# A change to a kernel

A Trainium2 kernel in raw Bass. Each change is traced through the code before it is run; then its result is given, and at the end why.

## The inputs

From the reference program:

~~~python
kernel_name = 'mk_decoder_postln_d1_seqx_r4_506d6e'
~~~

The reference program's inputs, by name, type and shape:

~~~text
x: float32 [32, 128, 256]
ctx_1024: float32 [32, 128, 256]
L0_attn_W_xproj: float32 [96, 256]
L0_attn_W_dt: float32 [256, 64]
L0_attn_b_dt: float32 [256]
L0_attn_A_log: float32 [256, 16]
L0_xattn_Wq: float32 [256, 256]
L0_xattn_Wk: float32 [256, 256]
L0_xattn_Wv: float32 [256, 256]
L0_xattn_Wo: float32 [256, 256]
L0_xattn_ln_gamma: float32 [256]
L0_xattn_ln_beta: float32 [256]
L0_ffn_Wg: float32 [256, 8]
L0_ffn_W1: float32 [8, 256, 1024]
L0_ffn_b1: float32 [8, 1024]
L0_ffn_W2: float32 [8, 1024, 256]
L0_ffn_b2: float32 [8, 256]
~~~

## The kernel

This version passes the check below. Parts that the changes do not touch are left out, as marked.

~~~python
from contextlib import ExitStack
import numpy as np
import concourse.bass as bass
from concourse import mybir
F32 = mybir.dt.float32
BF16 = mybir.dt.bfloat16
F32R = mybir.dt.float32r
I32 = mybir.dt.int32
ALU = mybir.AluOpType
ACT = mybir.ActivationFunctionType
AX = mybir.AxisListType
ds = bass.ds
P = 128
BATCH, SEQ, D = 32, 128, 256
T = BATCH * SEQ
KH = D // P
NT = T // P
NS, R = 16, 64
HEADS, DK = 16, 16
EXPERTS, FF = 8, 1024
TOPK = min(max(int(T * 2 / EXPERTS), 1), T)
EPS = 1e-5
ROW = D + EXPERTS
# ... lines 24 to 39 left out
class Scope:
    def __init__(self, nc, ctx, tag):
        self.nc, self.ctx, self.tag = nc, ctx, tag
    def sb(self, name, shape, dt=F32):
        return self.ctx.enter_context(self.nc.sbuf_tensor(f"{self.tag}_{name}", shape, dt))
    def ps(self, name, shape, dt=F32):
        return self.ctx.enter_context(self.nc.psum_tensor(f"{self.tag}_{name}_ps", shape, dt))
    def sem(self, name):
        return self.ctx.enter_context(self.nc.semaphore(f"{self.tag}_{name}"))
def scan_phase(nc, x1, ident, xT_dram, w_proj_dram, w_bc_dram, w_dt_dram, b_dt_dram, a_log_dram, sel_dram):
    with ExitStack() as ctx:
# ... lines 51 to 113 left out
        turned = s.sem("turned")
# ... lines 115 to 120 left out
        with nc.Block() as block:
            @block.sync
            def _(sp):
                sp.dma_start(w_proj[:], w_proj_dram).then_inc(const_loaded, 16)
                sp.dma_start(w_bc[:], w_bc_dram).then_inc(const_loaded, 16)
                sp.dma_start(xT[0][:], xT_dram[:, :, 0:GT]).then_inc(x_loaded[0], 16)
                sp.dma_start(w_dt[:], w_dt_dram).then_inc(const_loaded, 16)
                sp.dma_start(b_dt[:], b_dt_dram).then_inc(const_loaded, 16)
                sp.dma_start(a_log[:], a_log_dram).then_inc(const_loaded, 16)
                sp.dma_start(sel[:], sel_dram).then_inc(const_loaded, 16)
                sp.dma_start(ident[0][:], ident[1]).then_inc(const_loaded, 16)
                sp.dma_start(xT[1][:], xT_dram[:, :, GT:2 * GT]).then_inc(x_loaded[1], 16)
                with sp.Fori(1, GROUPS // 2) as i:
                    for par in range(2):
                        g = 2 * i + par
                        sp.wait_ge(y_started, g - 1)
                        sp.wait_ge(dx_ready, g - 1)
                        sp.dma_start(xT[par][:], xT_dram[:, :, ds(g * GT, GT)]).then_inc(x_loaded[par], 16)
            @block.tensor
            def _(pe):
# ... lines 141 to 233 left out
            def _(act):
# ... lines 235 to 325 left out
            def _(dve):
# ... lines 327 to 406 left out
            def _(pool):
                def step_sizes(i, par, first=False):
# ... lines 409 to 413 left out
                    pool.tensor_tensor(delta[par][:].rearrange("p k b t -> p k (b t)"), z_log[:], z_pos[:], ALU.add).then_inc(delta_ready, 1)
                def outputs(q, n):
# ... lines 416 to 418 left out
                    pool.tensor_tensor(hc[:, n % RING, :, :], state[:, n % RING, :, :],
                                       c_sb[:, n % RING, :].unsqueeze(1).broadcast_to([P, KH, GT]), ALU.mult).then_inc(hc_ready, 1)
# ... lines 421 to 438 left out
class Seq:
    def __init__(self, pair, offset):
        self.pair, self.offset = pair, offset
        self.parity = offset % 2
        self.half = pair + offset // 2
        self.b = 2 * pair + offset
    def plus(self, n):
        return Seq(self.pair, self.offset + n)
def since(eng, sem, count):
# ... lines 448 to 454 stand in the diff
        w_kv = s.sb("w_kv", [P, KH, 2 * D])
        w_o = s.sb("w_o", [P, KH, D])
        w_g = s.sb("w_g", [P, KH, EXPERTS])
        norm = s.sb("norm", [P, 2, KH])
        even_odd = s.sb("even_odd", [P, 2])
        affine = s.sb("affine", [P, 2, 2, KH])
        pick = s.sb("pick", [P, HEADS, P], BF16)
# ... lines 462 to 464 left out
        ctxT = [s.sb(f"ctxT{i}", [P, KH, P]) for i in range(2)]
# ... lines 466 to 522 left out
            step(Seq(0, NT + 1), "D")
        with nc.Block() as block:
            @block.sync
            def _(sp):
# ... lines 527 to 532 stand in the diff
                def spread_queries(q):
                    sp.wait_ge(m["qk_ready"], q.b + 1)
                    for j in range(4):
                        rows = slice(32 * j, 32 * j + 32)
                        sp.dma_start(qz[q.parity][rows, :, 2 * j:2 * j + 2, :], qT[q.parity][rows]).then_inc(qz_moved[q.parity], 16)
                def store(q):
                    sp.wait_ge(m["gate_ready"], q.b + 1)
                    sp.dma_start(table_dram[ds(q.b * SEQ, SEQ), :], row[q.parity][:]).then_inc(row_stored[q.parity], 16)
                    sp.dma_start(acc_dram[ds(q.b * SEQ, SEQ), :], row[q.parity][:, 0:D]).then_inc(row_stored[q.parity], 16)
                def step(q, stages):
                    if "A" in stages:
                        load_ctx(q.plus(1))
                    if "D" in stages:
                        store(q.plus(-2))
                    if "A" in stages:
                        spread_queries(q.plus(1))
                sp.wait_ge(m["set_up"], 7)
                passes(sp, step)
                for r in row_stored:
                    sp.wait_ge(r, 32 * (NT // 2))
            @block.gpsimd
            def _(pool):
                for i in range(2):
                    pool.memset(v1[i][:], 1.0).then_inc(m["set_up"], 1)
                    pool.memset(qz[i][:], 0.0).then_inc(m["set_up"], 1)
                pool.memset(eps[:], EPS).then_inc(m["set_up"], 1)
                pool.memset(neg_top[:], 0.0).then_inc(m["set_up"], 1)
                pool.tensor_copy(ident_bf[:], ident[:]).then_inc(m["set_up"], 1)
                def copy_x1(q):
                    since(pool, m["x1_turned"], q.b - 1)
                    pool.tensor_copy(x1b[q.parity][:], x1[:, ds(GB + q.b, 1), :].rearrange("p o d -> p (o d)")).then_inc(m["x1b_ready"], 1)
                def round_qk(q):
                    pool.wait_ge(m["qk_ready"], q.b + 1)
                    pool.sem_inc(m["qk_seen"], 1)
                    pool.tensor_copy(kb[:], kT[q.parity][:])
                    pool.tensor_copy(qb[:], qT[q.parity][:]).then_inc(m["qkb_ready"], 1)
                def step(q, stages):
                    if "X" in stages:
                        copy_x1(q.plus(2))
                    if "A" in stages:
                        round_qk(q.plus(1))
                copy_x1(Seq(0, 0))
                passes(pool, step)
            @block.tensor
            def _(pe):
# ... lines 578 to 713 left out
            def _(act):
# ... lines 715 to 773 left out
            def _(dve):
# ... lines 775 to 794 left out
                def negate(q):
                    dve.wait_ge(m["top_done"], 4 * (q.b + 1))
                    dve.tensor_scalar(neg_top[:, :, 0:4], top[:].rearrange("p (j h) -> p j h", h=4), -1.0, None, ALU.mult).then_inc(m["neg_ready"], 1)
                def divide(q):
# ... lines 799 to 802 left out
                    dve.tensor_tensor(mix[:], pv[:, :, 0:DK], inv_sum[:].unsqueeze(2).broadcast_to([P, HEADS, DK]),
                                      ALU.mult).then_inc(m["mix_ready"], 1)
                def residual(q):
                    dve.wait_ge(m["o_ready"], q.b + 1)
                    dve.tensor_tensor(res[:], o_ps[:, D:2 * D], x1[:, ds(GB + q.b, 1), :].rearrange("p o d -> p (o d)"),
                                      ALU.add).then_inc(m["res_ready"], 1)
# ... lines 809 to 811 left out
                def normalise(q):
                    dve.wait_ge(m["o_rstd_ready"], q.b + 1)
                    since(dve, row_stored[q.parity], 32 * q.half)
                    dve.tensor_scalar(row[q.parity][:, 0:D], res[:], o_mean[:, 0:1], o_rstd[:, 0:1], ALU.subtract,
                                      ALU.mult).then_inc(m["x2_ready"], 1)
                def sigmoid(q):
                    dve.wait_ge(m["g_exp_ready"], q.b + 1)
                    dve.tensor_scalar(g_den[:], g_exp[:], 1.0, None, ALU.add).then_inc(m["g_den_ready"], 1)
                    dve.wait_ge(m["g_den_ready"], q.b + 1)
                    dve.reciprocal(row[q.parity][:, D:D + EXPERTS], g_den[:])
                    dve.reciprocal(gate_all[:, q.parity, :, ds(q.half, 1)].rearrange("p e o -> p (e o)"), g_den[:]).then_inc(m["gate_ready"], 1)
# ... lines 823 to 842 left out
                        residual(p)
                dve.wait_ge(m["const_loaded"], 16 * consts)
                for i in range(2):
                    for e in range(2):
# ... lines 847 to 872 stand in the diff
        equal = s.sb("equal", [P, J])
        ones = s.sb("ones", [P, J])
        cum = s.sb("cum", [P, J])
        room = s.sb("room", [P, 1])
        start = s.sb("start", [P, 1])
        taken = s.sb("taken", [P, J])
        chosen = s.sb("chosen", [P, J])
        cum2 = s.sb("cum2", [P, J])
        start2 = s.sb("start2", [P, 1])
        slot = s.sb("slot", [P, J])
# ... lines 883 to 889 stand in the diff
        tiles = s.sb("tiles", [P, EXPERTS, 2, LO])
        token = s.sb("token", [HI, EXPERTS, LO], I32)
        gate_ps = s.ps("gate", [P, J])
# ... lines 893 to 899 stand in the diff
        totalled = s.sem("totalled")
        stepped = s.sem("stepped")
        chain = s.sem("chain")
        stage = s.sem("stage")
# ... lines 904 to 908 left out
        hi_ready = s.sem("hi_ready")
        lo_ready = s.sem("lo_ready")
        list_ready = s.sem("list_ready")
        token_ready = s.sem("token_ready")
        list_stored = s.sem("list_stored")
# ... lines 914 to 922 stand in the diff
            @block.tensor
            def _(pe):
# ... lines 925 to 934 stand in the diff
                pe.matmul(count_ps[:, 1:2], before[:], cum[:, J - 1:J], start=True, stop=True).then_inc(starts_ready, 1)
                pe.wait_ge(stage, 8)
                pe.matmul(count_ps[:, 2:3], before[:], cum2[:, J - 1:J], start=True, stop=True).then_inc(starts2_ready, 1)
                pe.wait_ge(stage, 13)
                for h in range(2):
                    for par in range(2):
# ... lines 941 to 949 stand in the diff
                            last = pe.matmul(list_ps[:, e, :], hi_hot[:, col, :], lo_val[:, col, :, :],
                                             start=(par == 0 and c == 0), stop=(par == 1 and c == CH - 1))
# ... lines 952 to 978 stand in the diff
                dve.tensor_scalar(room[:], count_ps[:, 0:1], -1.0, float(TOPK), ALU.mult, ALU.add)
                dve.tensor_copy(start[:], count_ps[:, 1:2]).then_inc(stage, 1)
                dve.wait_ge(stage, 5)
                dve.tensor_scalar(taken[:], cum[:], start[:, 0:1], room[:, 0:1], ALU.add, ALU.is_le).then_inc(stage, 1)
                dve.wait_ge(stage, 6)
# ... lines 984 to 990 stand in the diff
                dve.wait_ge(stage, 9)
                dve.scalar_tensor_tensor(slot[:], cum2[:], start2[:, 0:1], chosen[:], ALU.add, ALU.mult).then_inc(stage, 1)
                dve.wait_ge(stage, 10)
                dve.tensor_scalar(slot_i[:], slot[:], -1.0, None, ALU.add).then_inc(stage, 1)
                dve.wait_ge(stage, 11)
                dve.tensor_scalar(part_i[:, 0, :], slot_i[:], 5, None, ALU.arith_shift_right)
                dve.tensor_scalar(part_i[:, 1, :], slot_i[:], LO - 1, None, ALU.bitwise_and).then_inc(stage, 1)
                dve.wait_ge(stage, 12)
                dve.tensor_copy(part_f[:], part_i[:]).then_inc(stage, 1)
# ... lines 1000 to 1020 stand in the diff
        self.pair, self.number = pair + number // 4, number % 4
        self.parity = self.number // 2
        self.part = self.number % 2
        self.expert = 2 * self.pair + self.parity
# ... lines 1025 to 1049 stand in the diff
        gate = [s.sb(f"gate{i}", [P, ST]) for i in range(2)]
        x_hi = [s.sb(f"x_hi{i}", [P, KH, W], F32R) for i in range(2)]
        x_lo = [s.sb(f"x_lo{i}", [P, KH, W], F32R) for i in range(2)]
        hid = s.sb("hid", [P, 2, W])
        hid_hi = s.sb("hid_hi", [P, RING_H, W], F32R)
        hid_lo = s.sb("hid_lo", [P, RING_H, W], F32R)
        rows = [s.sb(f"rows{i}", [P, HS, D]) for i in range(2)]
        h_ps = [s.ps(f"h{i}", [P, W]) for i in range(2)]
# ... lines 1058 to 1065 stand in the diff
        scattered = [s.sem(f"scattered{i}") for i in range(2)]
        lst_ready = s.sem("lst_ready")
        gate_ready = s.sem("gate_ready")
# ... lines 1069 to 1077 stand in the diff
        hid_ready = s.sem("hid_ready")
        hid_used = s.sem("hid_used")
        biased = s.sem("biased")
# ... lines 1081 to 1091 stand in the diff
                half(Half(0, n))
            with eng.Fori(1, PAIRS - 1) as i:
                for n in range(4):
                    half(Half(i, n))
# ... lines 1096 to 1098 left out
        def has_next_expert(h):
            return not (isinstance(h.pair, int) and h.pair == PAIRS - 1 and h.parity == 1)
        with nc.Block() as block:
            @block.sync
            def _(sp):
# ... lines 1104 to 1113 stand in the diff
                    if not first:
                        sp.wait_ge(rows_ready, ST * (e - 1))
                    sp.dma_start(b2[par][:], b2_dram[ds(e, 1)].broadcast_to([P, D])).then_inc(b2_loaded[par], 16)
                load(0, 0, first=True)
                load(0, 1, first=True)
                with sp.Fori(1, PAIRS) as i:
                    load(i, 0)
                    load(i, 1)
            @block.gpsimd
            def _(pool):
                def gather(pair, par, first=False):
                    e = 2 * pair + par
                    if not first:
                        for part in range(2):
                            pool.wait_ge(scattered[part], 16 * HS * (e - 1))
                        pool.wait_ge(turned, 4 * (e - 1))
                        pool.wait_ge(gate_ready, e - 1)
                    pool.tensor_copy(lst[par][:], lists[:, ds(e, 1), :].rearrange("p o s -> p (o s)")).then_inc(lst_ready, 1)
# ... lines 1132 to 1137 left out
                def scatter(h):
                    for t in range(HS):
# ... lines 1140 to 1145 left out
                        pool.indirect_dma_start(out=acc_dram, out_offset=bass.IndirectOffsetOnAxis(ap=lst[h.parity][:, n:n + 1], axis=0),
                                                in_=rows[h.part][:, t, :], in_offset=None, compute_op=ALU.add
                                                ).then_inc(scattered[h.part], 16)
# ... lines 1149 to 1165 left out
            def _(pe):
# ... lines 1167 to 1173 left out
                def turn(h, k):
                    pe.wait_ge(gathered[h.parity], 16 * ST * (h.pair + 1))
# ... lines 1176 to 1178 left out
                    last.then_inc(turned, 1)
                def first(h, f):
                    if f == 0:
                        pe.wait_ge(x_ready, KH * (h.u + 1))
                        pe.wait_ge(w1_ready, PIECES * (h.expert + 1))
# ... lines 1184 to 1189 left out
                def second(h, f):
                    if f == 0:
                        pe.wait_ge(w2_ready, PIECES * (h.expert + 1))
                        since(pe, biased, 2 * h.u - 2)
                    pe.wait_ge(hid_ready, FT * h.u + f + 1)
# ... lines 1195 to 1214 left out
                turn(Half(0, 0), 1)
                halves(pe, half)
                for f in range(FT - LAG, FT):
                    second(Half(PAIRS - 1, 3), f)
# ... lines 1219 to 1229 stand in the diff
                    since(act, hid_ready, FT * h.u + f - 1)
                    act.wait_ge(h_ready, FT * h.u + f + 1)
                    act.activation(hid[:, f % 2, :], h_ps[f % 2][:], ACT.Gelu, bias=b1[h.parity][:, f:f + 1]).then_inc(gelu_done, 1)
                def round_hidden(h, f):
                    act.wait_ge(gelu_done, FT * h.u + f + 1)
                    since(act, hid_used, FT * h.u + f + 1 - RING_H)
                    act.activation(hid_hi[:, f % RING_H, :], hid[:, f % 2, :], ACT.Copy).then_inc(hid_high, 1)
                def half(h, before=True, after=True):
                    for f in range(FT):
# ... lines 1239 to 1256 stand in the diff
                                      ALU.subtract).then_inc(hid_ready, 1)
                def take_gates(h):
                    dve.wait_ge(gathered[h.parity], 16 * ST * (h.pair + 1))
                    dve.tensor_copy(gate[h.parity][:], xg[h.parity][:, :, ds(D + h.expert, 1)].rearrange("p s o -> p (s o)")).then_inc(gate_ready, 1)
                def split_rows(h, k):
                    dve.wait_ge(turned, KH * h.u + k + 1)
                    dve.tensor_copy(x_hi[h.part][:, k, :], t_ps[k][:]).then_inc(x_high, 1)
                    dve.wait_ge(x_high, KH * h.u + k + 1)
                    dve.tensor_tensor(x_lo[h.part][:, k, :], t_ps[k][:], x_hi[h.part][:, k, :].bitcast(F32), ALU.subtract).then_inc(x_ready, 1)
                def weigh(h):
                    dve.wait_ge(hid_used, FT * (h.u + 1))
                    since(dve, scattered[h.part], 16 * HS * h.expert)
                    dve.wait_ge(b2_loaded[h.parity], 16 * (h.pair + 1))
                    for b in range(2):
                        dve.tensor_tensor(rows[h.part][:, 2 * b:2 * b + 2, :], o_ps[2 * h.part + b][:].rearrange("p (t d) -> p t d", d=D),
                                          b2[h.parity][:].unsqueeze(1).broadcast_to([P, 2, D]), ALU.add).then_inc(biased, 1)
                    dve.wait_ge(gate_ready, h.expert + 1)
                    for t in range(HS):
# ... lines 1275 to 1277 left out
                        dve.tensor_scalar(rows[h.part][:, t, :], rows[h.part][:, t, :], gate[h.parity][:, n:n + 1], None,
                                          ALU.mult).then_inc(rows_ready, 1)
                def half(h, before=True, after=True):
                    for f in range(FT):
# ... lines 1282 to 1288 stand in the diff
                            if h.part == 1:
                                take_gates(h.plus(1))
# ... lines 1291 to 1298 stand in the diff
                halves(dve, half)
                weigh(Half(PAIRS - 1, 3))
def final_phase(nc, acc_dram, out_dram):
    C = 8
    CHUNKS = T // (P * C)
    with ExitStack() as ctx:
# ... lines 1305 to 1308 left out
        part = s.sb("part", [P, 4, C])
# ... lines 1310 to 1314 left out
        loaded = [s.sem(f"loaded{i}") for i in range(2)]
# ... lines 1316 to 1328 left out
        with nc.Block() as block:
            @block.sync
            def _(sp):
                def load(i, par):
                    c = 2 * i + par
                    since(sp, normed, c - 1)
                    sp.dma_start(a[par][:], acc_dram[ds(c * P * C, P * C), :].rearrange("(p t) d -> p t d", t=C)).then_inc(loaded[par], 16)
                both(sp, load)
            @block.scalar
            def _(act):
                def step(i, par):
                    c = 2 * i + par
                    act.wait_ge(moments, 3 * (c + 1))
                    act.activation(lnv[:], var[:], ACT.Ln, bias=eps[:, 0:1]).then_inc(lnv_ready, 1)
                    act.wait_ge(lnv_ready, c + 1)
                    since(act, normed, c)
                    act.activation(rstd[:], lnv[:], ACT.Exp, scale=-0.5).then_inc(rstd_ready, 1)
                    act.wait_ge(normed, c + 1)
                    act.dma_start(out_dram[ds(c * P * C, P * C), :].rearrange("(p t) d -> p t d", t=C), o[par][:]).then_inc(stored[par], 16)
                nc.scalar.preload_act_table_set("natural_log_exp_and_others")
                act.wait_ge(set_up, 1)
                both(act, step)
                for q in stored:
                    act.wait_ge(q, 16 * (CHUNKS // 2))
            @block.vector
            def _(dve):
                def step(i, par):
                    c = 2 * i + par
                    dve.wait_ge(loaded[par], 16 * (i + 1))
                    for t in range(C):
                        last = dve.bn_stats(stats[:, t, :], a[par][:, t, :])
                    last.then_inc(stats_ready, 1)
                    merge_moments(dve, stats, stats_ready, c + 1, part, mean, var, moments, c)
                    dve.wait_ge(rstd_ready, c + 1)
                    since(dve, stored[par], 16 * i)
                    for t in range(C):
                        last = dve.tensor_scalar(o[par][:, t, :], a[par][:, t, :], mean[:, t:t + 1], rstd[:, t:t + 1], ALU.subtract, ALU.mult)
                    last.then_inc(normed, 1)
                dve.memset(eps[:], EPS).then_inc(set_up, 1)
                both(dve, step)
def build(nc, xT, w_proj, w_bc, w_dt, b_dt, a_log, sel, ident_dram, ctxT, w_q, w_kv, w_o, w_g, norm, even_odd, pick,
          bits_i, bits_f, same, before, iota, place, w1, b1, w2, b2, out):
    table = nc.dram_tensor("table", (T, ROW), F32, kind="Internal").ap()
    acc = nc.dram_tensor("acc", (T, D), F32, kind="Internal").ap()
    lists = nc.dram_tensor("lists", (EXPERTS, TOPK), I32, kind="Internal").ap()
    with ExitStack() as ctx:
# ... lines 1375 to 1386 stand in the diff
           L0_ffn_W2, L0_ffn_b2):
    import ml_dtypes
    import concourse.bacc as bacc
    from concourse.bass_utils import run_bass_kernel_spmd
    def halves(a):
        return np.ascontiguousarray(a.reshape(KH, P, -1).transpose(1, 0, 2))
    x = np.asarray(x)
    w_xproj = np.asarray(L0_attn_W_xproj)
    w_bc = np.concatenate([w_xproj[R:]] * 3, axis=0)
    sel = np.zeros((96, 2 * NS, P), ml_dtypes.bfloat16)
# ... lines 1397 to 1403 stand in the diff
    place[:, 0] = np.arange(P)
    for parity in range(2):
        place[:, 1 + parity * 16:1 + (parity + 1) * 16] = 2 * np.arange(16) + parity
    head_of = np.arange(P) // DK % 2
    even_odd = np.stack([head_of == 0, head_of == 1], axis=1).astype(np.float32)
    pick = np.zeros((P, HEADS, P), ml_dtypes.bfloat16)
# ... lines 1410 to 1412 left out
    arrays = {
# ... lines 1414 to 1422 left out
        "w_q": halves(np.asarray(L0_xattn_Wq).T),
        "w_kv": halves(np.concatenate([np.asarray(L0_xattn_Wk).T, np.asarray(L0_xattn_Wv).T], axis=1)),
        "w_o": halves(np.asarray(L0_xattn_Wo).T),
        "w_g": halves(np.asarray(L0_ffn_Wg)),
# ... lines 1427 to 1434 stand in the diff
        "place": place,
        "w1": np.ascontiguousarray(np.asarray(L0_ffn_W1).reshape(EXPERTS, KH, P, FF).transpose(0, 2, 1, 3)),
        "b1": np.ascontiguousarray(np.asarray(L0_ffn_b1).reshape(EXPERTS, FF // P, P).transpose(0, 2, 1)),
        "w2": np.ascontiguousarray(np.asarray(L0_ffn_W2).reshape(EXPERTS, FF // P, P, D).transpose(0, 2, 1, 3)),
# ... lines 1439 to 1446 left out
~~~

## The check

Each version is built for the chip and then run in the instruction-level simulator with its race detector on. The run must end, and the outputs must be finite and agree with the reference within bounds. A version can fail by a data race, a semaphore race, a deadlock, NaN or inf, wrong values, a read of memory that it has not written, or a refusal by the build. The simulator fills memory that was never written with NaN and refuses most reads of bytes that still belong to an earlier tile.

## Change 1, to the kernel above

~~~diff
--- before.py
+++ after.py
@@ -448,7 +448,7 @@
     if not (isinstance(count, int) and count < 1):
         eng.wait_ge(sem, count)
 def attention_phase(nc, x1, ident, gate_all, ctxT_dram, w_q_dram, w_kv_dram, w_o_dram, w_g_dram, norm_dram,
-                    even_odd_dram, pick_dram, table_dram, acc_dram):
+                    even_odd_dram, pick_dram, table_dram, acc_dram, choice):
     with ExitStack() as ctx:
         s = Scope(nc, ctx, "attn")
         w_q = s.sb("w_q", [P, KH, D])
@@ -527,6 +527,7 @@
                 for sbuf, dram in ((w_q, w_q_dram), (w_kv, w_kv_dram), (w_o, w_o_dram), (w_g, w_g_dram),
                                    (norm, norm_dram), (even_odd, even_odd_dram), (pick, pick_dram)):
                     sp.dma_start(sbuf[:], dram).then_inc(m["const_loaded"], 16)
+                choice.load(sp)
                 def load_ctx(q):
                     since(sp, m["kv_ready"], q.b - 1)
                     sp.dma_start(ctxT[q.parity][:], ctxT_dram[:, :, ds(q.b * SEQ, SEQ)]).then_inc(ctx_loaded[q.parity], 16)
@@ -847,26 +848,70 @@
                         dve.tensor_scalar(affine[:, i, e, :], norm[:, i, :], even_odd[:, e:e + 1], None, ALU.mult).then_inc(m["affine_ready"], 1)
                 dve.wait_ge(m["set_up"], 7)
                 passes(dve, step)
-def choose_phase(nc, ident, gate_all, lists_dram, bits_i_dram, bits_f_dram, same_dram, before_dram, iota_dram, place_dram):
+class ChoiceConstants:
+    def __init__(self, s, bits_i, bits_f, same, before, iota, place):
+        self.drams = (bits_i, bits_f, same, before, iota, place)
+        self.bits_i = s.sb("bits_i", list(bits_i.shape), I32)
+        self.bits_f = s.sb("bits_f", list(bits_f.shape))
+        self.same = s.sb("same", [P, P])
+        self.before = s.sb("before", [P, P])
+        self.iota = s.sb("iota", [P, 32])
+        self.place = s.sb("place", [P, 1 + 2 * 16])
+        self.loaded = s.sem("choice_loaded")
+        self.count = 16 * len(self.drams)
+    def load(self, sp):
+        for sbuf, dram in zip((self.bits_i, self.bits_f, self.same, self.before, self.iota, self.place), self.drams):
+            sp.dma_start(sbuf[:], dram).then_inc(self.loaded, 16)
+class Weights:
+    PIECES = 8
+    PIECE = KH * FF // PIECES
+    def __init__(self, s):
+        self.w1 = s.sb("w1", [P, KH * FF])
+        self.w2 = s.sb("w2", [P, FF // P * D])
+        self.w1_hi = [s.sb(f"w1_hi{i}", [P, KH * FF], F32R) for i in range(2)]
+        self.w1_lo = [s.sb(f"w1_lo{i}", [P, KH * FF], F32R) for i in range(2)]
+        self.w2_hi = [s.sb(f"w2_hi{i}", [P, FF // P * D], F32R) for i in range(2)]
+        self.w2_lo = [s.sb(f"w2_lo{i}", [P, FF // P * D], F32R) for i in range(2)]
+        self.w1_loaded = s.sem("w1_loaded")
+        self.w2_loaded = s.sem("w2_loaded")
+        self.w_high = s.sem("w_high")
+        self.w1_ready = s.sem("w1_ready")
+        self.w2_ready = s.sem("w2_ready")
+    def piece(self, number, parity):
+        first = number < self.PIECES
+        stage, hi, lo, loaded, ready = ((self.w1, self.w1_hi, self.w1_lo, self.w1_loaded, self.w1_ready) if first else
+                                        (self.w2, self.w2_hi, self.w2_lo, self.w2_loaded, self.w2_ready))
+        c = slice(number % self.PIECES * self.PIECE, (number % self.PIECES + 1) * self.PIECE)
+        return stage[:, c], hi[parity][:, c], lo[parity][:, c], loaded, ready
+    def round(self, act, pair, parity, number):
+        stage, hi, _, loaded, _ = self.piece(number, parity)
+        act.wait_ge(loaded, 16 * (2 * pair + parity + 1))
+        act.activation(hi, stage, ACT.Copy).then_inc(self.w_high, 1)
+    def rest(self, engine, pair, parity, number):
+        stage, hi, lo, _, ready = self.piece(number, parity)
+        engine.wait_ge(self.w_high, 2 * self.PIECES * (2 * pair + parity) + number + 1)
+        engine.tensor_tensor(lo, stage, hi.bitcast(F32), ALU.subtract).then_inc(ready, 1)
+def choose_phase(nc, ident, gate_all, lists_dram, const, weights, w1_dram, w2_dram):
     CH = P // EXPERTS
     J = T // CH
-    NBITS = 30
+    ROUNDS = 15
     LO = 32
     HI = TOPK // LO
     M = 2 * P
     with ExitStack() as ctx:
         s = Scope(nc, ctx, "choose")
-        bits_i = s.sb("bits_i", [P, NBITS + 1], I32)
-        bits_f = s.sb("bits_f", [P, NBITS])
-        same = s.sb("same", [P, P])
-        before = s.sb("before", [P, P])
-        iota = s.sb("iota", [P, LO])
-        place = s.sb("place", [P, 1 + 2 * 16])
+        bits_i, bits_f, same, before, place = const.bits_i, const.bits_f, const.same, const.before, const.place
+        same_bf = s.sb("same_bf", [P, P], BF16)
+        iota_bf = s.sb("iota_bf", [P, LO], BF16)
+        tile_bf = s.sb("tile_bf", [P, 2 * CH], BF16)
         gate = s.sb("gate", [P, J])
-        hit = s.sb("hit", [P, J])
-        count = s.sb("count", [P, 1])
+        hit = s.sb("hit", [P, 3, J])
+        count = s.sb("count", [P, 3], BF16)
+        reach = s.sb("reach", [P, 3])
+        digit = s.sb("digit", [P, 1])
         limit = s.sb("limit", [P, 1], I32)
-        trial = s.sb("trial", [P, 1], I32)
+        base = s.sb("base", [P, 3], I32)
+        trial = s.sb("trial", [P, 3], I32)
         gain = s.sb("gain", [P, 1], I32)
         above = s.sb("above", [P, J])
         n_above = s.sb("n_above", [P, 1])
@@ -883,7 +928,7 @@
         slot_i = s.sb("slot_i", [P, J], I32)
         part_i = s.sb("part_i", [P, 2, J], I32)
         part_f = s.sb("part_f", [P, 2, J])
-        turned = s.sb("turned", [P, 2, M])
+        turned = s.sb("turned", [P, 2, M], BF16)
         hi_hot = s.sb("hi_hot", [P, M, HI], BF16)
         lo_hot = s.sb("lo_hot", [P, M, LO], BF16)
         lo_val = s.sb("lo_val", [P, M, 2, LO], BF16)
@@ -893,7 +938,6 @@
         count_ps = s.ps("count", [P, 4])
         turn_ps = s.ps("turn", [P, 2 * M])
         list_ps = s.ps("list", [HI, EXPERTS, 2 * LO])
-        loaded = s.sem("loaded")
         gate_turned = s.sem("gate_turned")
         started = s.sem("started")
         counted = s.sem("counted")
@@ -914,9 +958,8 @@
         with nc.Block() as block:
             @block.sync
             def _(sp):
-                for sbuf, dram in ((same, same_dram), (bits_i, bits_i_dram), (bits_f, bits_f_dram), (before, before_dram),
-                                   (iota, iota_dram), (place, place_dram)):
-                    sp.dma_start(sbuf[:], dram).then_inc(loaded, 16)
+                sp.dma_start(weights.w1[:], w1_dram[0].rearrange("p a b -> p (a b)")).then_inc(weights.w1_loaded, 16)
+                sp.dma_start(weights.w2[:], w2_dram[0].rearrange("p a b -> p (a b)")).then_inc(weights.w2_loaded, 16)
                 sp.wait_ge(token_ready, 1)
                 sp.dma_start(lists_dram.rearrange("e (h l) -> h e l", l=LO), token[:]).then_inc(list_stored, 16)
                 sp.wait_ge(list_stored, 16)
@@ -925,10 +968,11 @@
                 for par in range(2):
                     last = pe.transpose(gate_ps[:, par * P:(par + 1) * P], gate_all[:, par, :, :].rearrange("p e c -> p (e c)"), ident[:])
                 last.then_inc(gate_turned, 1)
-                pe.wait_ge(loaded, 16 * 6)
-                with pe.Fori(0, NBITS) as i:
+                pe.wait_ge(const.loaded, const.count)
+                pe.wait_ge(started, 4)
+                with pe.Fori(0, ROUNDS) as i:
                     pe.wait_ge(counted, i + 1)
-                    pe.matmul(count_ps[:, 0:1], same[:], count[:], start=True, stop=True).then_inc(totalled, 1)
+                    pe.matmul(count_ps[:, 0:3], same_bf[:], count[:], start=True, stop=True).then_inc(totalled, 1)
                 pe.wait_ge(stage, 3)
                 pe.matmul(count_ps[:, 0:1], same[:], n_above[:], start=True, stop=True).then_inc(above_summed, 1)
                 pe.wait_ge(stage, 4)
@@ -941,9 +985,9 @@
                         c = (2 * h + par) * P
                         last = pe.transpose(turn_ps[:, c:c + P], part_f[:, h, par * P:(par + 1) * P], ident[:])
                 last.then_inc(parts_turned, 1)
-                pe.wait_ge(hi_ready, 1)
-                pe.wait_ge(lo_ready, 3)
                 for e in range(EXPERTS):
+                    pe.wait_ge(hi_ready, e // 2 + 1)
+                    pe.wait_ge(lo_ready, 4 * (e // 2 + 1))
                     for par in range(2):
                         for c in range(CH):
                             col = par * P + e * CH + c
@@ -952,27 +996,43 @@
                 last.then_inc(list_ready, 1)
             @block.gpsimd
             def _(pool):
+                pool.wait_ge(const.loaded, const.count)
+                pool.tensor_copy(same_bf[:], same[:]).then_inc(started, 1)
+                pool.tensor_copy(iota_bf[:], const.iota[:]).then_inc(started, 1)
+                pool.tensor_copy(tile_bf[:], place[:, 1:1 + 2 * CH]).then_inc(started, 1)
                 pool.memset(ones[:], 1.0).then_inc(started, 1)
+                for number in range(2 * weights.PIECES):
+                    weights.rest(pool, 0, 0, number)
+            @block.scalar
+            def _(act):
+                for number in range(2 * weights.PIECES):
+                    weights.round(act, 0, 0, number)
             @block.vector
             def _(dve):
                 dve.memset(limit[:], 0)
-                dve.wait_ge(loaded, 16 * 6)
-                dve.tensor_copy(trial[:], bits_i[:, 0:1])
+                dve.wait_ge(const.loaded, const.count)
+                dve.tensor_copy(trial[:], bits_i[:, 0, :])
                 dve.wait_ge(gate_turned, 1)
                 dve.tensor_copy(gate[:], gate_ps[:]).then_inc(stepped, 1)
-                with dve.Fori(0, NBITS) as i:
-                    dve.wait_ge(stepped, i + 1)
-                    dve.tensor_scalar(hit[:], gate[:], trial[:].bitcast(F32), None, ALU.is_ge, ALU.add, accum_out=count[:]).then_inc(counted, 1)
+                with dve.Fori(0, ROUNDS) as i:
+                    dve.wait_ge(stepped, 2 * i + 1)
+                    for j in range(3):
+                        last = dve.tensor_scalar(hit[:, j, :], gate[:], trial[:, j:j + 1].bitcast(F32), None, ALU.is_ge, ALU.add,
+                                                 accum_out=count[:, j:j + 1])
+                    last.then_inc(counted, 1)
+                    dve.tensor_tensor(base[:], limit[:].broadcast_to([P, 3]), bits_i[:, ds(i + 1, 1), :].rearrange("p o b -> p (o b)"),
+                                      ALU.bitwise_or).then_inc(chain, 1)
                     dve.wait_ge(totalled, i + 1)
-                    dve.tensor_scalar(gain[:], count_ps[:, 0:1], float(TOPK), bits_f[:, ds(i, 1)], ALU.is_ge, ALU.mult).then_inc(chain, 1)
-                    dve.wait_ge(chain, 2 * i + 1)
-                    dve.tensor_tensor(limit[:], limit[:], gain[:], ALU.bitwise_or).then_inc(chain, 1)
-                    dve.wait_ge(chain, 2 * i + 2)
-                    dve.tensor_tensor(trial[:], limit[:], bits_i[:, ds(i + 1, 1)], ALU.bitwise_or).then_inc(stepped, 1)
-                dve.wait_ge(stepped, NBITS + 1)
-                dve.tensor_scalar(above[:], gate[:], trial[:].bitcast(F32), None, ALU.is_gt, ALU.add, accum_out=n_above[:]).then_inc(stage, 3)
-                dve.tensor_scalar(equal[:], gate[:], trial[:].bitcast(F32), None, ALU.is_equal).then_inc(started, 1)
-                dve.wait_ge(started, 2)
+                    dve.tensor_scalar(reach[:], count_ps[:, 0:3], float(TOPK), None, ALU.is_ge, ALU.add, accum_out=digit[:]).then_inc(chain, 1)
+                    dve.wait_ge(chain, 3 * i + 2)
+                    dve.tensor_scalar(gain[:], digit[:], bits_f[:, ds(i, 1)], None, ALU.mult).then_inc(chain, 1)
+                    dve.wait_ge(chain, 3 * i + 3)
+                    dve.tensor_tensor(trial[:], base[:], gain[:].broadcast_to([P, 3]), ALU.bitwise_or).then_inc(stepped, 1)
+                    dve.tensor_tensor(limit[:], limit[:], gain[:], ALU.bitwise_or).then_inc(stepped, 1)
+                dve.wait_ge(stepped, 2 * ROUNDS + 1)
+                dve.tensor_scalar(above[:], gate[:], trial[:, 0:1].bitcast(F32), None, ALU.is_gt, ALU.add, accum_out=n_above[:]).then_inc(stage, 3)
+                dve.tensor_scalar(equal[:], gate[:], trial[:, 0:1].bitcast(F32), None, ALU.is_equal).then_inc(started, 1)
+                dve.wait_ge(started, 5)
                 dve.tensor_tensor_scan(cum[:], ones[:], equal[:], 0.0, ALU.mult, ALU.add).then_inc(stage, 1)
                 dve.wait_ge(above_summed, 1)
                 dve.wait_ge(starts_ready, 1)
@@ -984,7 +1044,7 @@
                 dve.tensor_tensor(equal[:], equal[:], taken[:], ALU.mult).then_inc(stage, 1)
                 dve.wait_ge(stage, 7)
                 dve.tensor_tensor(chosen[:], above[:], equal[:], ALU.add).then_inc(started, 1)
-                dve.wait_ge(started, 3)
+                dve.wait_ge(started, 6)
                 dve.tensor_tensor_scan(cum2[:], ones[:], chosen[:], 0.0, ALU.mult, ALU.add).then_inc(stage, 1)
                 dve.wait_ge(starts2_ready, 1)
                 dve.tensor_copy(start2[:], count_ps[:, 2:3]).then_inc(stage, 1)
@@ -1000,21 +1060,26 @@
                 dve.wait_ge(parts_turned, 1)
                 dve.tensor_copy(turned[:].rearrange("p h m -> p (h m)"), turn_ps[:]).then_inc(turned_ready, 1)
                 dve.wait_ge(turned_ready, 1)
-                dve.tensor_tensor(lo_hot[:], turned[:, 1, :].unsqueeze(2).broadcast_to([P, M, LO]),
-                                  iota[:].unsqueeze(1).broadcast_to([P, M, LO]), ALU.is_equal).then_inc(lo_ready, 1)
-                dve.tensor_tensor(hi_hot[:], turned[:, 0, :].unsqueeze(2).broadcast_to([P, M, HI]),
-                                  iota[:].unsqueeze(1).broadcast_to([P, M, HI]), ALU.is_equal).then_inc(hi_ready, 1)
-                dve.wait_ge(lo_ready, 1)
-                dve.tensor_scalar(lo_val[:, :, 0, :], lo_hot[:], place[:, 0:1], None, ALU.mult).then_inc(lo_ready, 1)
-                for par in range(2):
-                    for e in range(EXPERTS):
-                        col = par * P + e * CH
-                        last = dve.tensor_tensor(lo_val[:, col:col + CH, 1, :], lo_hot[:, col:col + CH, :],
-                                                 place[:, 1 + par * CH:1 + (par + 1) * CH].unsqueeze(2).broadcast_to([P, CH, LO]), ALU.mult)
-                last.then_inc(lo_ready, 1)
+                by_parity = lambda t: t.rearrange("p (r m) -> p r m", r=2)
+                BLOCK = 2 * CH
+                for b in range(EXPERTS // 2):
+                    cols = slice(b * BLOCK, (b + 1) * BLOCK)
+                    for hot, n, ready in ((lo_hot, 1, lo_ready), (hi_hot, 0, hi_ready)):
+                        dve.tensor_tensor(hot[:].rearrange("p (r m) l -> p r m l", r=2)[:, :, cols, :],
+                                          by_parity(turned[:, n, :])[:, :, cols].unsqueeze(3).broadcast_to([P, 2, BLOCK, LO]),
+                                          iota_bf[:].unsqueeze(1).unsqueeze(1).broadcast_to([P, 2, BLOCK, LO]), ALU.is_equal).then_inc(ready, 1)
+                    dve.wait_ge(lo_ready, 4 * b + 1)
+                    dve.tensor_scalar(lo_val[:].rearrange("p (r m) a l -> p r m a l", r=2)[:, :, cols, 0, :],
+                                      lo_hot[:].rearrange("p (r m) l -> p r m l", r=2)[:, :, cols, :], place[:, 0:1], None, ALU.mult).then_inc(lo_ready, 1)
+                    for par in range(2):
+                        c = slice(par * P + b * BLOCK, par * P + (b + 1) * BLOCK)
+                        dve.tensor_tensor(lo_val[:, c, 1, :].rearrange("p (e c) l -> p e c l", e=2),
+                                          lo_hot[:, c, :].rearrange("p (e c) l -> p e c l", e=2),
+                                          tile_bf[:, par * CH:(par + 1) * CH].unsqueeze(1).unsqueeze(3).broadcast_to([P, 2, CH, LO]),
+                                          ALU.mult).then_inc(lo_ready, 1)
                 dve.wait_ge(list_ready, 1)
                 dve.tensor_copy(tiles[:HI].rearrange("p e a l -> p e (a l)"), list_ps[:]).then_inc(stepped, 1)
-                dve.wait_ge(stepped, NBITS + 2)
+                dve.wait_ge(stepped, 2 * ROUNDS + 2)
                 dve.scalar_tensor_tensor(token[:], tiles[:HI, :, 1, :], float(P), tiles[:HI, :, 0, :], ALU.mult, ALU.add).then_inc(token_ready, 1)
 class Half:
     def __init__(self, pair, number):
@@ -1025,25 +1090,20 @@
         self.u = 4 * self.pair + self.number
     def plus(self, n):
         return Half(self.pair, self.number + n)
-def expert_phase(nc, ident, lists_dram, table_dram, acc_dram, w1_dram, b1_dram, w2_dram, b2_dram):
+def expert_phase(nc, ident, weights, lists_dram, table_dram, acc_dram, w1_dram, b1_dram, w2_dram, b2_dram):
     FT = FF // P
     ST = TOPK // P
     HS = ST // 2
     W = HS * P
-    PIECE = KH * FF // FT
-    PIECES = FT
+    PIECES = weights.PIECES
     LAG = 2
     RING_H = 4
     with ExitStack() as ctx:
         s = Scope(nc, ctx, "expert")
         lists = s.sb("lists", [P, EXPERTS, ST], I32)
         lst = [s.sb(f"lst{i}", [P, ST], I32) for i in range(2)]
-        w1 = s.sb("w1", [P, KH * FF])
-        w2 = s.sb("w2", [P, FT * D])
-        w1_hi = [s.sb(f"w1_hi{i}", [P, KH * FF], F32R) for i in range(2)]
-        w1_lo = [s.sb(f"w1_lo{i}", [P, KH * FF], F32R) for i in range(2)]
-        w2_hi = [s.sb(f"w2_hi{i}", [P, FT * D], F32R) for i in range(2)]
-        w2_lo = [s.sb(f"w2_lo{i}", [P, FT * D], F32R) for i in range(2)]
+        w1_hi, w1_lo, w2_hi, w2_lo = weights.w1_hi, weights.w1_lo, weights.w2_hi, weights.w2_lo
+        w1_ready, w2_ready = weights.w1_ready, weights.w2_ready
         b1 = [s.sb(f"b1{i}", [P, FT]) for i in range(2)]
         b2 = [s.sb(f"b2{i}", [P, D]) for i in range(2)]
         xg = [s.sb(f"xg{i}", [P, ST, ROW]) for i in range(2)]
@@ -1058,8 +1118,6 @@
         o_ps = [s.ps(f"o{i}", [P, 2 * D]) for i in range(4)]
         t_ps = [s.ps(f"t{i}", [P, W]) for i in range(2)]
         lists_loaded = s.sem("lists_loaded")
-        w1_loaded = s.sem("w1_loaded")
-        w2_loaded = s.sem("w2_loaded")
         b1_loaded = [s.sem(f"b1_loaded{i}") for i in range(2)]
         b2_loaded = [s.sem(f"b2_loaded{i}") for i in range(2)]
         gathered = [s.sem(f"gathered{i}") for i in range(2)]
@@ -1069,9 +1127,6 @@
         turned = s.sem("turned")
         x_high = s.sem("x_high")
         x_ready = s.sem("x_ready")
-        w_high = s.sem("w_high")
-        w1_ready = s.sem("w1_ready")
-        w2_ready = s.sem("w2_ready")
         h_ready = s.sem("h_ready")
         gelu_done = s.sem("gelu_done")
         hid_high = s.sem("hid_high")
@@ -1081,11 +1136,6 @@
         rows_ready = s.sem("rows_ready")
         waited = s.sem("waited")
         PAIRS = EXPERTS // 2
-        def weight_piece(e, number, parity):
-            first = number < PIECES
-            stage, hi, lo, loaded = (w1, w1_hi, w1_lo, w1_loaded) if first else (w2, w2_hi, w2_lo, w2_loaded)
-            c = slice(number % PIECES * PIECE, (number % PIECES + 1) * PIECE)
-            return stage[:, c], hi[parity][:, c], lo[parity][:, c], loaded
         def halves(eng, half):
             half(Half(0, 0), before=False)
             for n in range(1, 4):
@@ -1104,10 +1154,11 @@
                 sp.dma_start(lists[:], lists_dram.rearrange("e (p s) -> p e s", s=ST)).then_inc(lists_loaded, 16)
                 def load(pair, par, first=False):
                     e = 2 * pair + par
-                    since(sp, w1_ready, PIECES * e)
-                    sp.dma_start(w1[:], w1_dram[ds(e, 1)].rearrange("o p a b -> (o p) (a b)")).then_inc(w1_loaded, 16)
-                    since(sp, w2_ready, PIECES * e)
-                    sp.dma_start(w2[:], w2_dram[ds(e, 1)].rearrange("o p a b -> (o p) (a b)")).then_inc(w2_loaded, 16)
+                    if not (first and par == 0):
+                        sp.wait_ge(w1_ready, PIECES * e)
+                        sp.dma_start(weights.w1[:], w1_dram[ds(e, 1)].rearrange("o p a b -> (o p) (a b)")).then_inc(weights.w1_loaded, 16)
+                        sp.wait_ge(w2_ready, PIECES * e)
+                        sp.dma_start(weights.w2[:], w2_dram[ds(e, 1)].rearrange("o p a b -> (o p) (a b)")).then_inc(weights.w2_loaded, 16)
                     if not first:
                         sp.wait_ge(gelu_done, 2 * FT * (e - 1))
                     sp.dma_start(b1[par][:], b1_dram[ds(e, 1)].rearrange("o p a -> (o p) a")).then_inc(b1_loaded[par], 16)
@@ -1219,11 +1270,6 @@
             @block.scalar
             def _(act):
                 nc.scalar.preload_act_table_set("gelu_and_others")
-                def round_weights(pair, parity, number):
-                    e = 2 * pair + parity
-                    stage, hi, _, loaded = weight_piece(e, number, parity)
-                    act.wait_ge(loaded, 16 * (e + 1))
-                    act.activation(hi, stage, ACT.Copy).then_inc(w_high, 1)
                 def gelu(h, f):
                     if f == 0:
                         act.wait_ge(b1_loaded[h.parity], 16 * (h.pair + 1))
@@ -1239,18 +1285,11 @@
                         gelu(h, f)
                         if has_next_expert(h):
                             n = h.plus(2)
-                            round_weights(n.pair, n.parity, FT * h.part + f)
+                            weights.round(act, n.pair, n.parity, FT * h.part + f)
                         round_hidden(h, f)
-                for number in range(2 * PIECES):
-                    round_weights(0, 0, number)
                 halves(act, half)
             @block.vector
             def _(dve):
-                def rest_of_weights(pair, parity, number):
-                    e = 2 * pair + parity
-                    stage, hi, lo, _ = weight_piece(e, number, parity)
-                    dve.wait_ge(w_high, 2 * PIECES * e + number + 1)
-                    dve.tensor_tensor(lo, stage, hi.bitcast(F32), ALU.subtract).then_inc(w1_ready if number < PIECES else w2_ready, 1)
                 def rest_of_hidden(h, f):
                     dve.wait_ge(hid_high, FT * h.u + f + 1)
                     dve.tensor_tensor(hid_lo[:, f % RING_H, :], hid[:, f % 2, :], hid_hi[:, f % RING_H, :].bitcast(F32),
@@ -1282,7 +1321,7 @@
                         rest_of_hidden(h, f)
                         if has_next_expert(h):
                             n = h.plus(2)
-                            rest_of_weights(n.pair, n.parity, FT * h.part + f)
+                            weights.rest(dve, n.pair, n.parity, FT * h.part + f)
                         if before and f == LAG:
                             weigh(h.plus(-1))
                         if after and f == 4:
@@ -1291,8 +1330,6 @@
                             split_rows(h.plus(1), 0)
                         if after and f == 6:
                             split_rows(h.plus(1), 1)
-                for number in range(2 * PIECES):
-                    rest_of_weights(0, 0, number)
                 take_gates(Half(0, 0))
                 split_rows(Half(0, 0), 0)
                 split_rows(Half(0, 0), 1)
@@ -1375,12 +1412,15 @@
         s = Scope(nc, ctx, "all")
         ident = s.sb("ident", [P, P])
         gate_all = s.sb("gate_all", [P, 2, EXPERTS, NT // 2])
+        choice = ChoiceConstants(s, bits_i, bits_f, same, before, iota, place)
         with ExitStack() as front:
             x1 = Scope(nc, front, "front").sb("x1", [P, GB + NT, D])
             scan_phase(nc, x1, (ident, ident_dram), xT, w_proj, w_bc, w_dt, b_dt, a_log, sel)
-            attention_phase(nc, x1, ident, gate_all, ctxT, w_q, w_kv, w_o, w_g, norm, even_odd, pick, table, acc)
-        choose_phase(nc, ident, gate_all, lists, bits_i, bits_f, same, before, iota, place)
-        expert_phase(nc, ident, lists, table, acc, w1, b1, w2, b2)
+            attention_phase(nc, x1, ident, gate_all, ctxT, w_q, w_kv, w_o, w_g, norm, even_odd, pick, table, acc, choice)
+        with ExitStack() as back:
+            weights = Weights(Scope(nc, back, "weights"))
+            choose_phase(nc, ident, gate_all, lists, choice, weights, w1, w2)
+            expert_phase(nc, ident, weights, lists, table, acc, w1, b1, w2, b2)
         final_phase(nc, acc, out)
 def kernel(x, ctx_1024, L0_attn_W_xproj, L0_attn_W_dt, L0_attn_b_dt, L0_attn_A_log, L0_xattn_Wq, L0_xattn_Wk,
            L0_xattn_Wv, L0_xattn_Wo, L0_xattn_ln_gamma, L0_xattn_ln_beta, L0_ffn_Wg, L0_ffn_W1, L0_ffn_b1,
@@ -1397,7 +1437,7 @@
     for part in range(3):
         for n in range(2 * NS):
             sel[32 * part + n, n, :] = 1
-    bits = np.array([1 << b for b in range(29, -1, -1)] + [0], np.int32)
+    bits = np.array([[n << shift for n in (1, 2, 3)] for shift in range(28, -1, -2)] + [[0, 0, 0]], np.int32)
     expert_of = np.arange(P) // (P // EXPERTS)
     same = expert_of[:, None] == expert_of[None, :]
     place = np.zeros((P, 1 + NT), np.float32)
@@ -1427,8 +1467,8 @@
         "norm": np.ascontiguousarray(np.stack([np.asarray(a).reshape(KH, P) for a in (L0_xattn_ln_gamma, L0_xattn_ln_beta)]).transpose(2, 0, 1)),
         "even_odd": even_odd,
         "pick": pick,
-        "bits_i": np.tile(bits, (P, 1)),
-        "bits_f": np.tile(bits[:-1].astype(np.float32), (P, 1)),
+        "bits_i": np.tile(bits, (P, 1, 1)),
+        "bits_f": np.tile(bits[:-1, 0].astype(np.float32), (P, 1)),
         "same": same.astype(np.float32),
         "before": (same & (np.arange(P)[:, None] < np.arange(P)[None, :])).astype(np.float32),
         "iota": np.tile(np.arange(32, dtype=np.float32), (P, 1)),
~~~

### Trace

1. Hunks in order.
 - `attention_phase` gains `choice`; its `sp` queue issues `choice.load(sp)`, six DMAs on `choice_loaded`.
 - `ChoiceConstants` and `Weights` move constants and weight buffers into longer scopes, with `w_high`, `w1_ready` and `w2_ready`.
 - `choose_phase`: 30 one-bit rounds become 15 two-bit rounds. `hit` is [P,3,J], `count` BF16 [P,3]; `reach` and `base` [P,3] and `digit` [P,1] appear and `trial` becomes [P,3], with bf16 copies of `same`, `iota` and the tile numbers. `turned` becomes BF16.
 - In the same phase, one-hots go in four blocks on `hi_ready`/`lo_ready`, and `sp`, `act` and `pool` prepare expert 0's weights.
 - `expert_phase` drops expert 0's load, round and rest.
 - `build` and `kernel` change scopes and the `bits` tables.

2. Constants. `self.count` is 16*6 = 96. All six DMAs add 16 to a semaphore nothing else increments, so 96 means all landed. PE, pool and DVE each wait `const.loaded` before touching the constants. The buffers are in scope "all", allocated before `scan_phase`, so no other phase holds those bytes. `same`, `bits_i`, `before`, `place` are rebound from `const`, and `iota` is read as `const.iota`: no name is lost.

3. Space. The constants take 192+60+512+512+128+132 = 1536 bytes. The scan and attention totals are left out, so no sum can be formed; growth is small. In the back scope, weights are 10 tiles of 8 KiB = 80 KiB. Choose holds one-hots 16+16+32 KiB plus roughly 25 KiB, about 170 KiB together. Expert replaces equal tiles. Both sit well under 208 KiB.

4. `started`. Pool adds four: `same_bf`, `iota_bf`, `tile_bf`, `ones`. PE waits 4 before the loop. Could DVE's `equal` increment stand in for a pool one? DVE reaches it only after `totalled` 15, which needs PE past `started` 4. So 5 and 6 are met by exact sets, and the later DVE reads of `iota_bf` and `tile_bf` follow them.

5. Search, round 0. `gate` copied gives `stepped` 1; the earlier `trial` copy and `limit` memset precede it on the in-order DVE. Wait 2*0+1 = 1. Three hits write `count[:, 0..2]`, and `counted` goes to 1 on the last. `base` = 0 | bits[1] adds chain 1. PE's matmul writes `count_ps[:, 0:3]`, `totalled` 1. `reach` adds chain 2, and the wait 3*0+2 = 2 covers `base` and `digit`. `gain` makes 3, waited at 3. `trial` and `limit` raise `stepped` to 3 = 2*1+1.

6. Round 7: `stepped` 15, chain from 21 to 24, waits 23 and 24 agree. Round 14: wait 29; `base` reads `bits_i[:, 15, :]`, the zero row of 16; `stepped` ends at 31 = 2*ROUNDS+1. The matmul of the next round needs `counted`, which follows `stepped`, hence after `reach` read PSUM; no bank collision. `count` is rewritten only after `totalled`. `gain` and `base` are rewritten after the `stepped` wait covers both their readers.

7. Values. `digit` counts how many of 1, 2, 3 units are reached; counts fall monotonically, so it is the two-bit digit. `gain` = digit * 2^shift is at most 3*2^28, exact in fp32. The next trial is old limit | next bits | gain, all disjoint bits. Bits 29..0 suffice, as a gate of 1.0 is 0x3F800000. Trial patterns stay below 0x40000000, so none is NaN.

8. Does BF16 `count` lose anything? J = 4096/16 = 256, so a count is 0..256, every integer of which bf16 holds. `same_bf` is 0/1, and the matmul sums in fp32. The Trainium skill describes VectorE compute as fp32 internally. Whether the builder objects to a bf16 `accum_out` no printed line shows; exact sums give no numerical failure, though the refusal risk remains.

9. `turned` in BF16: TOPK = 1024, so `slot_i` runs -1..1023; `>>5` gives -1..31 and `&31` gives 0..31, exact. `turn_ps` and `part_f` stay F32, so the transpose dtype is unchanged.

10. One-hot block b = 0: cols 0:32, output [P,2,32,32], three free dims; inputs broadcast to the same shape. Parity r and expert e land at r*128+e*16+c, the index PE uses as `par * P + e * CH + c`. Per block `lo_ready` gains 1+1+2 = 4 and `hi_ready` 1. DVE waits 4b+1: 1, 5, 9, 13. PE for e = 0,1 waits hi 1, lo 4; e = 4 waits 3 and 12; e = 7 waits 4 and 16. All increments come from DVE in order.

11. Is DVE writing where PE reads? Block b writes cols 32b..32b+31 in both halves, PE reads earlier blocks; bytes are disjoint. `tile_bf[:, par*16:...]` broadcast over e gives 2c+par, at most 31; `place[:, 0:1]` at most 127; both exact in bf16. `list_ps` is 8*64*4 = 2048 bytes, one bank; each expert's group closes before the next start clears the bits, and DVE reads only after `list_ready`. `stepped` then becomes 32 = 2*ROUNDS+2.

12. Weights, expert 0. `sp` loads w1 and w2, 16 each. `act` waits 16, `w_high` rises 1..16. Pool waits number+1 and adds `w1_ready` 8, `w2_ready` 8. Pool operands are SBUF only, so GpSimd's lack of PSUM is no obstacle; subtract is elementwise. No table problem arises: Copy is a filler function in every table set, per the Trainium skill's activation page.

13. Expert phase. `load(0, 0)` skips the weights; `load(0, 1)` waits `w1_ready` 8 and `w2_ready` 8 before overwriting the stages. Those come from pool. Could DVE's expert 1 increments mix in? They need `w_high` ≥ 17, which needs `loaded` 32, hence the second load, hence pool's full 8. `act` round for e = 1 waits 16*2. The counts carry over since the semaphores live in the back scope. The last expert's guard `has_next_expert` is unchanged. PE's waits `PIECES * (h.expert + 1)` use the same semaphores through the rebound names.

14. `choose` tiles freed before expert: pool and act write only `weights` after their early copies, so a late piece touches bytes that stay allocated, and readers wait on `w1_ready` and `w2_ready`.

15. Weighing: no deadlock, race or wrong value appears. The riskiest new access is PE reading blockwise one-hots while DVE fills later blocks, closed by `pe.wait_ge(lo_ready, 4 * (e // 2 + 1))` with its `hi_ready` twin. Residual doubt lies with build checks on the bf16 accumulator and with unseen space totals. The forecast is a pass.

Verdict before the run: it passes the check (chance of passing: 77 in 100).

### Result

The version passed the check.

## Why change 1 passed

A near version failed with a data race:

~~~text
RaceCondition: Single-core race (core 0)
WRITE(choose_hit) without proper synchronization with prior op WRITE(choose_hit) which is DVE instruction #1393, but this WRITE is only synchronized with DVE instructions through #1392.
[cut]
~~~

From that version to this one:

~~~diff
--- before.py
+++ after.py
@@ -906,5 +906,5 @@
         tile_bf = s.sb("tile_bf", [P, 2 * CH], BF16)
         gate = s.sb("gate", [P, J])
-        hit = s.sb("hit", [P, J])
+        hit = s.sb("hit", [P, 3, J])
         count = s.sb("count", [P, 3], BF16)
         reach = s.sb("reach", [P, 3])
@@ -1018,5 +1018,5 @@
                     dve.wait_ge(stepped, 2 * i + 1)
                     for j in range(3):
-                        last = dve.tensor_scalar(hit[:], gate[:], trial[:, j:j + 1].bitcast(F32), None, ALU.is_ge, ALU.add,
+                        last = dve.tensor_scalar(hit[:, j, :], gate[:], trial[:, j:j + 1].bitcast(F32), None, ALU.is_ge, ALU.add,
                                                  accum_out=count[:, j:j + 1])
                     last.then_inc(counted, 1)
~~~

The easiest place to break was the inner `for j in range(3)`. It issues three DVE instructions with no wait between them, and each writes a full [P, J] comparison result that no printed line reads; only `accum_out` is used.

The passing version writes `hit[:, j, :]` of a `[P, 3, J]` tile and `count[:, j:j + 1]`, so the three instructions write disjoint bytes. Between rounds, `dve.wait_ge(stepped, 2 * i + 1)` stands before the same planes are written again, and its increments come after the round's `totalled` wait.

The near version wrote all of `hit[:]` three times. Its message names two unsynchronised WRITEs of `choose_hit`: the prior one is DVE #1393, while the later is synchronised only through #1392. The message does not name the later instruction; likely the pair is the j = 0 and j = 1 comparisons of one round.

The deciding rule comes from the message: issue order on DVE does not order two writes of the same bytes without a wait. The language's statement that same-engine waits are often required agrees. In the earlier kernel there was one `hit` write per round, behind `dve.wait_ge(stepped, i + 1)`. Whether the overlap in an unread scratch tile would alter results on a chip is not run.

The trace in hindsight. The forecast rested mainly on steps 5 and 6, whose semaphore counts recount correctly: `stepped` 2*15+1 = 31 and chain 3 per round.

Step 5 says "Three hits write `count[:, 0..2]`" but does not examine the comparison outputs themselves, which is the place the near version broke; step 15 puts the main risk on PE's blockwise reads instead.

Step 3 left the scan and attention totals unformed because those lines are left out. Step 14 covers only late pool and act pieces; it does not treat the other engines at the phase boundary.

The result settles two doubts for this build and simulator: the bf16 `accum_out` is accepted, and the space suffices.

To carry over. When one DVE comparison becomes several issued back to back, check the main output of each as well as its `accum_out`: even an unread scratch output needs its own bytes, or a wait or an explicit drain between the writes.
